# A change to a kernel

A Trainium2 kernel in raw Bass. Each change is traced through the code before it is run; then its result is given, and at the end why.

## The inputs

From the reference program:

~~~python
kernel_name = 'mk_xattn_ffn_d4_seqx_r8_612d60'
~~~

The reference program's inputs, by name, type and shape:

~~~text
x: float32 [8, 128, 128]
ctx_1024: float32 [8, 128, 128]
L0_xattn_wq_w: float32 [128, 128]
L0_xattn_wq_b: float32 [128]
L0_xattn_wk_w: float32 [128, 128]
L0_xattn_wk_b: float32 [128]
L0_xattn_wv_w: float32 [128, 128]
L0_xattn_wv_b: float32 [128]
L0_xattn_wo_w: float32 [128, 128]
L0_xattn_wo_b: float32 [128]
L0_ffn_Wg: float32 [128, 8]
L0_ffn_gamma: float32 [8, 128]
L0_ffn_beta: float32 [8, 128]
L0_ffn_W1: float32 [8, 128, 512]
L0_ffn_b1: float32 [8, 512]
L0_ffn_W2: float32 [8, 512, 128]
L0_ffn_b2: float32 [8, 128]
L1_xattn_Wk: float32 [128, 128]
L1_xattn_bk: float32 [128]
L1_xattn_Wv: float32 [128, 128]
L1_xattn_bv: float32 [128]
L1_xattn_Wq: float32 [16, 128, 128]
L1_xattn_bq: float32 [16, 128]
L1_xattn_Wo: float32 [2048, 128]
L1_xattn_bo: float32 [128]
L1_xattn_Wg: float32 [128, 512]
L1_xattn_bg: float32 [512]
L1_xattn_Wl: float32 [128, 512]
L1_xattn_bl: float32 [512]
L1_xattn_Wm: float32 [512, 128]
L1_xattn_bm: float32 [128]
L1_xattn_g1: float32 [128]
L1_xattn_b1: float32 [128]
L1_xattn_g2: float32 [128]
L1_xattn_b2: float32 [128]
L1_ffn_Wg: float32 [128, 16]
L1_ffn_bg: float32 [16]
L1_ffn_bias: float32 [16]
L1_ffn_W1: float32 [16, 128, 256]
L1_ffn_b1: float32 [16, 256]
L1_ffn_W2: float32 [16, 256, 128]
L1_ffn_b2: float32 [16, 128]
L2_xattn_Wq: float32 [128, 128]
L2_xattn_bq: float32 [128]
L2_xattn_Wk: float32 [128, 128]
L2_xattn_bk: float32 [128]
L2_xattn_Wv: float32 [128, 128]
L2_xattn_bv: float32 [128]
L2_xattn_Wo: float32 [128, 128]
L2_xattn_bo: float32 [128]
L2_ffn_router_w: float32 [8, 128]
L2_ffn_w_gate: float32 [8, 128, 512]
L2_ffn_w_up: float32 [8, 128, 512]
L2_ffn_w_down: float32 [8, 512, 128]
L3_xattn_w_sim: float32 [384]
L3_xattn_b_sim: float32 [1]
L3_xattn_W_qv: float32 [512, 128]
L3_xattn_b_qv: float32 [128]
L3_ffn_router_w: float32 [8, 128]
L3_ffn_router_b: float32 [8]
L3_ffn_w1: float32 [8, 128, 512]
L3_ffn_b1: float32 [8, 512]
L3_ffn_w2: float32 [8, 512, 128]
L3_ffn_b2: float32 [8, 128]
L3_ffn_gamma: float32 [128]
L3_ffn_beta: float32 [128]
~~~

## The kernel

This version passes the check below. Parts that the changes do not touch are left out, as marked.

~~~python
import concourse.bass as bass
from concourse import mybir
from contextlib import ExitStack
NB, P, D = 8, 128, 128
T = NB * P
H = 16
DH = D // H
E0, F0 = 8, 512
E1, F1 = 16, 256
E2, F2 = 8, 512
F3 = 512
FM = 512
# ... lines 13 to 17 left out
    at = 0
# ... lines 19 to 22 left out
_place(COLS, [("bq0", 1), ("bk0", 1), ("gamma0", E0), ("beta0", E0 + 1), ("b1_0", E0 * F0 // P),
              ("bk1", 1), ("bq1", H), ("bg1", FM // P), ("bl1", FM // P), ("b1_1", E1 * F1 // P),
              ("bq2", 1), ("bk2", 1), ("w1s", 1), ("w2s", 1), ("w3s", 1), ("b1_3", F3 // P)])
_place(ROWS, [("bv0", D), ("bo0", D), ("bv1", D), ("bo1", D), ("bm1", D), ("g1", D), ("be1", D),
# ... lines 27 to 37 left out
def pipelined(eng, order, groups, iterations, close):
    for stage, n, back in stages(order, groups, True, False):
        stage(0, n)
    close()
    if iterations > 1:
        with eng.Fori(1, iterations) as it:
            for stage, n, back in stages(order, groups, True, True):
                stage(it - back, n)
            close()
    for stage, n, back in stages(order, groups, False, True):
        stage(iterations - 1, n)
    close()
class Steps:
    def __init__(self, eng, sem):
        self.eng, self.sem, self.n = eng, sem, 0
# ... lines 53 to 60 left out
def build(nc, x_in, ctx_in, ctxT_in, cols_in, rows_in, sq_in, w0_in, w1q_in, w1o_in, w1m_in, w1_in,
# ... lines 62 to 69 left out
    with ctx:
        def sb(name, shape, dt=F32):
            return ctx.enter_context(nc.sbuf_tensor(name, shape, dt))
        def sem(name):
            return ctx.enter_context(nc.semaphore(name))
# ... lines 75 to 80 left out
        iv = sb("values_ctx", [P, NB, D])
        mv = sb("values_state", [P, NB, D])
        xm = iv
# ... lines 84 to 91 left out
        scratch = sb("scratch", [P, 10, 512])
        hT_all = sb("hidden", [P, 2, 4, 512])
        def part(at, **sizes):
            return scratch[:, at:at + 2, :].rearrange("p a (h t) -> p a h t", **sizes)
# ... lines 96 to 105 left out
        qmk = part(2, t=P)
        mva = part(4, t=D)
        heads = part(6, t=D)
        y_wide = scratch[:, 8, :]
        hT = hT_all
        normed = scratch[:, 4:8, :].rearrange("p (s a) t -> p s (a t)", s=2)
# ... lines 112 to 117 left out
        cw_wide = scratch[:, 0:4, :].rearrange("p (s a) t -> p s (a t)", s=2)
# ... lines 119 to 128 left out
        headsT_hi, headsT_lo, headsT_hi32 = h_hi[:, 4:6, :], h_lo[:, 4:6, :], h_hi32[:, 4:6, :]
        wq_hi = (in_hi[:, 1, :], w_hi[:, 1, :])
        wq_lo = (in_lo[:, 1, :], w_lo[:, 1, :])
        wo_hi = (w2_hi[:, :, :].rearrange("p a t -> p (a t)"), h_hi[:, 6:8, :].rearrange("p a t -> p (a t)"))
        wo_lo = (w2_lo[:, :, :].rearrange("p a t -> p (a t)"), h_lo[:, 6:8, :].rearrange("p a t -> p (a t)"))
        def head_part(pair, h):
            return pair[h // 8][:, h % 8 * D:(h % 8 + 1) * D]
        def head_group(raw, k):
            return raw[:, 8 * k:8 * k + 8, :].rearrange("p h d -> p (h d)")
# ... lines 138 to 144 stand in the diff
        mean_var = sb("mean_var", [P, NB, 2])
        var_eps = sb("var_eps", [P, NB])
        rstd = sb("rstd", [P, NB])
        neg_max = sb("neg_max", [P, 8, 4])
        neg_max8 = neg_max[:, :, :].rearrange("p (n a) i -> p n (a i)", a=2)
        UNITS = 2 * NB
        r_wide = sb("inverse_sums_wide", [P, 4, H, DH])
        r_spread = scratch[:, 8:10, :].rearrange("p a t -> p (a t)")
        out_copy = sb("att_unscaled", [D, 2, P])
# ... lines 154 to 180 left out
        def col(name, i=0, n=1):
            at = COLS[name][0] + i
            return cols[:, bass.ds(at, n)] if not isinstance(at, int) else cols[:, at:at + n]
# ... lines 184 to 198 left out
        bank = [banks[i // 2][:, i % 2, :] for i in range(8)]
# ... lines 200 to 217 left out
        dve_steps = sem("dve_steps")
# ... lines 219 to 231 left out
        values_copied = sem("values_copied")
# ... lines 233 to 242 left out
        v_ready = [sem("v_ready_plain"), sem("v_ready_pruned")]
        out_done = [sem("out_done_plain"), sem("out_done_pruned")]
        out_copied = [sem("out_copied_plain"), sem("out_copied_pruned")]
        sums_done = sem("sums_done")
        ranked_read = sem("ranked_read")
        kept_ready = sem("kept_ready")
        keptT_done = sem("keptT_done")
        v_kept_ready = sem("v_kept_ready")
        y_attn_done = sem("y_attn_done")
# ... lines 252 to 257 stand in the diff
        wide_probsT_ready = sem("wide_probsT_ready")
        qmk_ready = sem("qmk_ready")
        self_w_ready = sem("self_w_ready")
        mva_ready = sem("mva_ready")
        pv_done = sem("pv_done")
        heads_ready = sem("heads_ready")
        headsT_done = sem("headsT_done")
        headsT_ready = sem("headsT_ready")
        wo_done = sem("wo_done")
        router_done = sem("router_done")
# ... lines 268 to 342 left out
        class FFN:
            def __init__(self, experts, width, gated, first, bias, up_bias):
                self.E, self.FC, self.gated = experts, width // P, gated
                self.first, self.bias, self.up_bias = first, bias, up_bias
# ... lines 347 to 367 left out
        class Experts(FFN):
            def __init__(self, experts, width, gated, first, bias, before, cw_rows):
                super().__init__(experts, width, gated, first, bias, None)
# ... lines 371 to 535 left out
        def _(pool):
            st = Steps(pool, pool_steps)
            pool.memset(ident[:, :], 0.0).then_inc(st.sem, st.one())
            pool.memset(head_mask[:, :], 1.0).then_inc(st.sem, st.one())
            pool.memset(neg_half[:, :], -0.5).then_inc(st.sem, st.one())
            pool.memset(ones[:, :], 1.0).then_inc(st.sem, st.one())
# ... lines 542 to 545 left out
            pool.affine_select(out=ident[:, :], in_=ident[:, :], compare_op=ALU.not_equal,
# ... lines 547 to 574 left out
            def narrow_attention(prune):
                def spread_queries_keys(it, n):
# ... lines 577 to 582 left out
                    for masked, keys in ((k_mask_hi, in_hi), (k_mask_lo, in_lo)):
                        pool.tensor_tensor(masked[:, at, :, :],
                                           keys[:, 0, tok][:, None, :].broadcast_to([D, 4, P]),
                                           head_mask[:, :, None].broadcast_to([D, 4, P]), ALU.mult)\
                            .then_inc(st.sem, st.one())
                    if n % 8 == 0:
                        pool.wait_ge(queries_ready, 2 * prune + n // 8 + 1)
                    pool.tensor_copy(q_b_hi[:, at, :], qT[:, tok]).then_inc(st.sem, st.one())
                    pool.wait_ge(st.sem, st.n)
                    pool.tensor_tensor(q_b_lo[:, at, :], qT[:, tok], q_b_hi[:, at, :],
                                       ALU.subtract).then_inc(qk_ready[prune], 1)
                def spread_values(it, n):
                    if n % 8 == 0:
                        pool.wait_ge(values_copied, 2 * prune + n // 8 + 1)
                    if prune and n >= 4:
                        pool.wait_ge(v_kept_ready, n // 4)
                    elif n >= 4:
                        pool.wait_ge(out_done[prune], n // 2 - 1)
                    four = [P, 4, 4, 32]
                    v_b = iv[:, n // 2, :].rearrange("p (j c) -> p j c", j=4)
                    pool.tensor_tensor(v_wide[:, n // 2 % 2, :, :].rearrange("p (j i) c -> p j i c", j=4),
                                       v_b[:, :, None, :].broadcast_to(four),
                                       slot_mask[:, None, :, :].broadcast_to(four), ALU.mult)\
                        .then_inc(v_ready[prune], 1)
                def widen(it, n):
                    pool.wait_ge(inverse_ready[prune], n + 1)
                    if prune and n >= 8:
# ... lines 610 to 614 left out
                def add_bias(it, n):
                    pool.tensor_tensor(x[:, :, :], x[:, :, :], row_b("bo2" if prune else "bo0"), ALU.add)\
                        .then_inc(x_bias_ready, 1)
                batches = range(0, UNITS, 2)
                if prune:
                    pipelined(pool, [(spread_queries_keys, batches, 0), (add_bias, (0,), 3),
# ... lines 621 to 623 left out
                else:
                    pipelined(pool, [(spread_queries_keys, batches, 0), (add_bias, (0,), 5),
# ... lines 626 to 689 left out
            def mlp_rows():
                pool.wait_ge(rows_wanted, 1)
                pool.sem_inc(rows_wanted, -1)
                pool.tensor_tensor(mv[:, :, :], xm[:, :, :], row_b("bm1"), ALU.add).then_inc(rows_added, 1)
                pool.tensor_tensor(x[:, :, :], x[:, :, :], row_b("be2"), ALU.add).then_inc(rows_added, 1)
# ... lines 695 to 703 left out
            def wide_attention():
                def self_products(it, n):
                    if n % 16 == 0:
                        pool.wait_ge(keys_ready, 3 + n // 16)
                    pool.wait_ge(qh_ready, n + 1)
                    tok = slice(n // 16 * 512, n // 16 * 512 + 512)
                    pool.tensor_tensor(scratch[:, 2 + n % 2, :], scratch[:, n % 2, :], qT[:, tok], ALU.mult)\
# ... lines 711 to 719 left out
                def add_row(it, n):
                    four = slice(0, 4) if n == 9 else slice(4, 8)
                    pool.tensor_tensor(xn[:, four, :], xn[:, four, :],
                                       row("bo1")[:, None, :].broadcast_to([P, 4, D]), ALU.add)\
# ... lines 724 to 742 left out
                pipelined(pool, [(lambda it, n: inverse_roots((0,)), (15,), 12), (self_values, range(32), 4),
# ... lines 744 to 761 left out
            pool.memset(scratch[:, 8:10, :], 0.0).then_inc(st.sem, st.one())
# ... lines 763 to 777 left out
        def _(act):
            st = Steps(act, act_steps)
            def evacuate_transposed(dst, also=(), split=False, at=0):
                for half in range(2):
# ... lines 782 to 784 left out
                    act.activation(dst[:, tokens], bank[at + half][:, :], ACT.Copy).then_inc(st.sem, st.one())
                    if split:
                        act.activation(in_hi[:, 0, tokens], bank[at + half][:, :], ACT.Copy)\
# ... lines 788 to 795 left out
            def enter_halves(f, begun=False):
                def take(half):
# ... lines 798 to 801 left out
                    act.activation(in_hi[:, 0, tokens], source, ACT.Copy).then_inc(st.sem, st.one())
                    act.activation(xnT[:, tokens], source, ACT.Copy).then_inc(st.sem, st.one())
# ... lines 804 to 809 left out
            def enter_narrow(prune):
                for half in range(2):
                    tokens = slice(half * 512, (half + 1) * 512)
                    act.wait_ge(keys_projected, 2 * prune + half + 1)
                    act.activation(in_hi[:, 0, tokens], bank[2 + half][:, :], ACT.Identity,
                                   bias=col("bk2" if prune else "bk0")).then_inc(keys_rounded, 1)
                for half in range(2):
# ... lines 817 to 819 left out
                    act.activation(xnT[:, tokens], bank[half][:, :], ACT.Copy).then_inc(feat_ready, 1)
            def narrow_attention(prune):
                def exps(it, n):
                    act.wait_ge(neg_max_ready[prune], n + 1)
                    for i in range(8):
                        h = 8 * (n % 2) + i
                        act.activation(prob[:, n // 2 % 2, h, :], b8(n % (2 if prune else 3))[:, i, :], ACT.Exp,
                                       bias=neg_max8[:, n % 4, i:i + 1],
                                       accum_out=z[:, n // 2 % 2, h:h + 1]).then_inc(exps_done[prune], 1)
                def copy_first(it, n):
                    act.wait_ge(first_turned[prune], n + 1)
                    h = 8 * (n % 2)
                    act.activation(probT_all[n // 4 % 2][:, n // 2 % 2, h:h + 4, :], b4(6), ACT.Copy)\
                        .then_inc(first_copied[prune], 1)
                if prune:
                    pipelined(act, [(exps, range(UNITS), 1), (copy_first, range(UNITS), 2)], UNITS, 1, st.close)
                else:
                    pipelined(act, [(exps, range(UNITS), 1)], UNITS, 1, st.close)
            def round_heads():
                act.wait_ge(w1_attn_loaded, 32)
                for raw, hi in ((wq1, wq_hi), (wo1, wo_hi)):
                    for k in range(2):
                        act.activation(hi[k], head_group(raw, k), ACT.Copy).then_inc(attn_rounded, 1)
            def evacuate_context_keys():
                for half in range(2):
                    act.wait_ge(projected_act, half + 1)
                    act.activation(kT[:, half * 512:(half + 1) * 512], bank[2 + half][:, :], ACT.Identity,
                                   bias=col("bk1")).then_inc(keys_ready, 1)
            def evacuate_state_keys(it, half):
                act.wait_ge(projected_act, half + 3)
                act.activation(qT[:, half * 512:(half + 1) * 512], bank[2 + half][:, :], ACT.Identity,
                               bias=col("bk1")).then_inc(keys_ready, 1)
            def take_tokens(it, half):
                act.wait_ge(transposed, 1)
                act.sem_inc(transposed, -1)
                tokens = slice(half * 512, (half + 1) * 512)
                act.activation(xnT[:, tokens], bank[4 + half][:, :], ACT.Copy).then_inc(feat_ready, 1)
# ... lines 857 to 862 stand in the diff
                        .then_inc(wide_probsT_ready, 1)
                def round_headsT(it, n):
                    act.wait_ge(headsT_done, n + 1)
                    act.activation(headsT_hi[:, n % 2, :], bank[5][:, :], ACT.Copy).then_inc(headsT_hi_ready, 1)
                def copy_sums(it, n):
                    act.wait_ge(wo_done, 1 + n // 16)
                    act.activation(y_wide, bank[6][:, :], ACT.Copy).then_inc(y_copied, 1)
                def exps(it, n):
                    act.wait_ge(wide_max_ready, n + 1)
                    for i in range(4):
                        act.activation(prob[:, 0, 4 * (n % 2) + i, :], b4(1 + n % 2)[:, i, :],
                                       ACT.Exp, bias=neg_max[:, n % 8, i:i + 1], scale=SC1,
                                       accum_out=z[:, 0, 4 * (n % 2) + i:4 * (n % 2) + i + 1])\
                            .then_inc(wide_probs_ready, 1)
                    act.activation(self_exp[:, n % 2, :], self_arg[:, n % 2, :], ACT.Exp)\
                        .then_inc(wide_probs_ready, 1)
# ... lines 879 to 884 stand in the diff
                act.wait_ge(gap_ready, 1)
                act.sem_inc(gap_ready, -1)
                act.activation(gap_exp[:, :], gap[:, :], ACT.Exp).then_inc(gap_exp_ready, 1)
            def ffn(f, enter=True, begun=False):
                tokens_in = enter_halves(f, begun) if enter else None
                def hidden(i, n):
                    half, e = n % 2, 2 * i + n // 2
                    for fc in range(f.FC):
                        if tokens_in and isinstance(i, int) and i == 0 and (n, fc) == f.second_half_at():
# ... lines 894 to 896 left out
                        kw = {"bias": col(f.bias, e * f.FC + fc)} if f.bias else {}
# ... lines 898 to 903 left out
            def mixed(f):
                tokens_in = enter_halves(f)
                def first_layer(s, fc):
# ... lines 907 to 910 left out
                    kw = {"bias": col(f.bias, e * f.FC + fc)} if f.bias else {}
                    act.activation(h_full[:, j, :], bank[f.hidden_bank(s, fc)][:, :], f.first, **kw)\
                        .then_inc(first_ready, 1)
                def high_part(s, fc):
                    j = f.slot(s, fc)
                    act.wait_ge(weighted_ready, f.weighted_count(s, fc))
                    if f.gated:
                        act.activation(h_hi[:, j, :], bank[f.up_bank(s, fc)][:, :], ACT.Copy).then_inc(hi_ready, 1)
# ... lines 919 to 925 left out
                def round_first(e):
# ... lines 927 to 930 left out
                    act.activation(w_hi[:, e % 2, n], w_in[:, n], ACT.Copy).then_inc(w1_rounded, 1)
                def round_second(e):
# ... lines 933 to 937 left out
                    act.activation(w2_hi[:, e % 2, n], w_out[:, e % 2, n], ACT.Copy).then_inc(w2_rounded, 1)
                def copy_weights():
                    for half in range(2):
                        act.wait_ge(cw_turned, f.at["turned"] + half + 1)
                        act.activation(cwT[0:f.E, half * 512:(half + 1) * 512],
                                       bank[f.turned[half]][0:f.E, :], ACT.Copy).then_inc(cw_rows_ready, 1)
# ... lines 944 to 976 left out
                for half in range(2):
                    act.wait_ge(outputs_done, f.outputs_count(f.steps - 2 + half))
                    act.activation(y_feat[:, 4 * half:4 * half + 4, :], b4(f.sums[half]), ACT.Copy)\
# ... lines 980 to 983 left out
            for dst, half, at, done in ((xnT, 0, 4, feat_ready), (kT, 0, 6, feat_ready_dve),
# ... lines 985 to 987 left out
                act.activation(dst[:, half * 512:(half + 1) * 512], bank[at][:, :], ACT.Copy).then_inc(done, 1)
# ... lines 989 to 991 left out
            take_tokens(0, 0)
            evacuate_state_keys(0, 0)
# ... lines 994 to 1001 left out
            for g in range(2):
                act.wait_ge(x3_neg, 1)
                act.sem_inc(x3_neg, -1)
                for i in range(4):
                    b = 4 * g + i
                    act.activation(prob[:, 0, b, :], b4(g)[:, i, :], ACT.Exp,
                                   bias=neg_max[:, g, i:i + 1], accum_out=z[:, 0, b:b + 1])\
# ... lines 1009 to 1013 left out
            act.activation(batt2[:, :], batt[:, :], ACT.Exp, bias=bstat[:, 0:1],
# ... lines 1015 to 1019 left out
        def _(pe):
            def mm(o, l, rh, start=True, stop=True, **kw):
                return pe.matmul(o, l, rh, start=start, stop=stop, **kw)
            def transpose_half(half, src, at):
                pe.wait_ge(norm_tok_ready, 1)
                pe.sem_inc(norm_tok_ready, -1)
                for i in range(4):
                    t = pe.transpose(b4(at)[:, i, :], src[:, 4 * half + i, :], ident[:, :])
# ... lines 1028 to 1031 left out
            def project(weight, src, at, halves=(0, 1), done=projected):
                for half in halves:
                    mm(bank[at + half][:, :], weight, src[:, half * 512:(half + 1) * 512])\
                        .then_inc(done, 1)
            def project_tok(weight, src, at, halves=(0, 1)):
                for b in range(4 * halves[0], 4 * halves[-1] + 4):
                    m = mm(b4(at + b // 4)[:, b % 4, :], src[:, b * P:(b + 1) * P], weight)
                    if b % 4 == 3:
                        m.then_inc(projected, 1)
            def split_products(o, left, right, start, stop):
                mm(o, left(LOW), right(HIGH), start=start, stop=False)
                mm(o, left(HIGH), right(LOW), start=False, stop=False)
                return mm(o, left(HIGH), right(HIGH), start=False, stop=stop)
            def attention_output(prune, weight, half, at):
                pe.wait_ge(out_copied[prune], (2 if prune else 4) * (half + 1))
                for i in range(4):
                    b = 4 * half + i
                    m = mm(b4(at)[:, i, :], attT[:, b * P:(b + 1) * P], weight)
                m.then_inc(y_attn_done, 1)
            def narrow_attention(prune):
# ... lines 1052 to 1054 left out
                def scores(it, n):
# ... lines 1056 to 1058 left out
                    if n == 2 and not prune:
                        pe.wait_ge(values_copied, 2)
# ... lines 1061 to 1065 left out
                    for left, right in ((q_b_lo, k_mask_hi), (q_b_hi, k_mask_lo), (q_b_hi, k_mask_hi)):
                        for g in range(2):
                            p = slice(32 * (2 * (n % 2) + g), 32 * (2 * (n % 2) + g) + 32)
                            m = mm(banks[n % slots][:, g, :], left[p, at, :],
# ... lines 1070 to 1072 left out
                def turn(it, n):
# ... lines 1074 to 1078 left out
                    for part, done in ((0, first_turned), (1, second_turned)):
# ... lines 1080 to 1083 left out
                        for i in range(4):
                            t = pe.transpose(b4(6 + part)[:, i, :],
                                             prob[:, n // 2 % 2, 8 * (n % 2) + 4 * part + i, :], ident[:, :])
                        t.then_inc(done[prune], 1)
                def head_outputs(o, source, turned, at):
                    for i in range(4):
                        for j in range(4):
                            h = 4 * j + i
                            m = mm(o[32 * j:32 * j + 32, :], source[:, at, h, :], turned[:, at, h, :],
                                   start=(i == 0), stop=(i == 3))
                    return m
                def values(it, n):
                    pe.wait_ge(inverse_wide_ready[prune], n + 1)
                    pe.wait_ge(v_ready[prune], n // 2 + 1)
                    pe.wait_ge(second_copied[prune], n + 1)
                    at = n // 2 % 2
                    pe.transpose(bank[7][:, 256:256 + P],
                                 r_wide[:, n // 2 % 4, :, :].rearrange("p h d -> p (h d)"), ident[:, :])
                    head_outputs(bank[7][:, 0:P], v_wide, probT_all[0], at).then_inc(out_done[prune], 1)
                def column_sums(it, n):
                    pe.wait_ge(inverse_ready[prune], n + 1)
                    if n == 0:
                        pe.wait_ge(values_copied, 4)
                    elif n % 4 == 0 and n >= 8:
                        pe.wait_ge(out_copied[prune], n // 4 - 1)
                    for i in range(8):
                        own = slice(32 * (i % 4), 32 * (i % 4) + 32)
                        m = mm(bank[4 + n // 4 % 2][own, 0:P], inverse_column(n, i),
                               prob[:, n // 2 % 2, 8 * (n % 2) + i, :],
                               start=(n % 4 == 0 and i < 4), stop=(n % 4 == 3 and i >= 4))
                    m.then_inc(sums_done, 1)
                def turn_kept(it, n):
                    pe.wait_ge(kept_ready, n // 4 + 1)
                    pe.transpose(bank[4 + n // 4 % 2][:, P:2 * P], kept[:, :], ident[:, :])\
                        .then_inc(keptT_done, 1)
                def values_kept(it, n):
# ... lines 1120 to 1124 left out
                    for at in range(2):
                        pe.transpose(out_bank[:, at * P:at * P + P],
                                     r_wide[:, n // 4 % 2 * 2 + at, :, :].rearrange("p h d -> p (h d)"), ident[:, :])
# ... lines 1128 to 1139 left out
                if prune:
                    pipelined(pe, [(scores, range(UNITS), 0), (rest_queries, (0,), 0),
# ... lines 1142 to 1145 left out
                else:
                    pipelined(pe, [(scores, range(UNITS), 0), (rest_queries, (0,), 0),
                                   (values, range(1, UNITS, 2), 3), (turn, range(UNITS), 2),
                                   (first_output, (0,), 17)], UNITS, 1, lambda: None)
            def wide_attention():
                def queries(it, n):
                    h, tokens = n % 16, slice(n // 16 * 512, n // 16 * 512 + 512)
                    if n % 16 == 0:
                        pe.wait_ge(input_ready, 1)
                        pe.sem_inc(input_ready, -1)
                    if n == 0:
                        pe.wait_ge(attn_split, 1)
                    elif n == 8:
                        pe.wait_ge(attn_split, 3)
                    split_products(bank[0][:, :], lambda part: head_part((wq_lo, wq_hi)[part], h),
                                   lambda part: (in_lo, in_hi)[part][:, 0, tokens], True, True)\
                        .then_inc(heads_q_done, 1)
                def turn_state(it, n):
                    transpose_half(1, xn, 5)
                def state_rest(it, n):
                    pe.wait_ge(feat_ready, 1)
                    pe.sem_inc(feat_ready, -1)
                    project(w("wk1"), xnT, 2, (1,), projected_act)
                    project_tok(w("wv1"), xnT, 4, (0,))
                    pe.wait_ge(keys_ready, 4)
                    project_tok(w("wv1"), xnT, 4, (1,))
                def self_scores(it, n):
                    if n > 0:
# ... lines 1174 to 1182 stand in the diff
                        b = n // 16 * 4 + i
                        mm(b4(1 + n % 2)[:, i, :], qh[:, n % 2, i, :], kT[:, b * P:(b + 1) * P])
                def turn(it, n):
                    pe.wait_ge(wide_probs_ready, 5 * (n + 1))
                    if n == 20:
                        pe.wait_ge(y_read, 1)
                    for i in range(4):
                        t = pe.transpose(b4(3)[:, i, :], prob[:, 0, 4 * (n % 2) + i, :], ident[:, :])
                    t.then_inc(wide_probsT_done, 1)
                def values(it, n):
# ... lines 1193 to 1195 left out
                    for i in range(4):
                        m = mm(b4(4)[:, i, :], probT[:, 0, 4 * (n % 2) + i, :], iv[:, n // 16 * 4 + i, :])
                    m.then_inc(pv_done, 1)
                def turn_heads(it, n):
                    pe.wait_ge(heads_ready, 4 * (n + 1))
                    for i in range(4):
                        t = pe.transpose(b4(5)[:, i, :], heads[:, n % 2, i, :], ident[:, :])
# ... lines 1203 to 1215 left out
                    if h == H - 1:
                        m.then_inc(wo_done, 1)
                def turn_sums(it, n):
                    pe.wait_ge(y_copied, 1 + n // 16)
                    for i in range(4):
                        t = pe.transpose(b4(3)[:, i, :], y_wide[:, i * P:(i + 1) * P], ident[:, :])
                    t.then_inc(y_turned, 1)
                def enter_mlp(it, n):
                    pe.wait_ge(wide_max_ready, 32)
# ... lines 1225 to 1230 stand in the diff
                for b in range(NB):
                    m = mm(bank[at][:, b * experts:(b + 1) * experts], src[:, b * P:(b + 1) * P], weight)
                m.then_inc(router_done, 1)
            def turn_weights(experts):
                pe.wait_ge(cw_ready, 1)
                pe.sem_inc(cw_ready, -1)
                pe.wait_ge(logits_read, 1)
                pe.sem_inc(logits_read, -1)
                pe.wait_ge(y_free, 3)
                pe.sem_inc(y_free, -2)
                for b in range(NB):
                    t = pe.transpose(b4(4 + b // 4)[0:experts, b % 4, :], cw[:, b, 0:experts], ident[:, :])
                t.then_inc(cwT_done, 1)
            def bias_products(b2, experts):
# ... lines 1245 to 1249 left out
                for b in range(NB):
                    m = mm(b4(4 + b // 4)[:, b % 4, :], cwT[0:experts, b * P:(b + 1) * P], b2[0:experts, :])
                m.then_inc(bias_done, 1)
            def ffn(f, b2=None, source=None, router=None):
# ... lines 1254 to 1284 left out
                def output(i, n):
# ... lines 1286 to 1293 left out
                    for t in range(4):
                        tokens = slice(t * P, (t + 1) * P)
                        for fc in range(f.FC):
                            m = mm(b4(f.output_bank(n))[:, t, :], hT[:, half, fc, tokens], f.w2(sub, fc),
# ... lines 1298 to 1331 left out
            def mixed(f, b2, source, router):
# ... lines 1333 to 1373 left out
                def turn_weights():
# ... lines 1375 to 1378 left out
                    for half in range(2):
                        if f.gated and half == 1:
                            pe.wait_ge(outputs_read, f.read_count(0))
                        for i in range(4):
                            t = pe.transpose(b4(f.turned[half])[0:f.E, i, :], cw[:, 4 * half + i, 0:f.E],
                                             ident[:, :])
                        t.then_inc(cw_turned, 1)
                def plain_output(s):
# ... lines 1387 to 1400 left out
                    for t in range(4):
                        for fc in range(f.FC):
                            m = mm(b4(f.plain_banks[s])[:, t, :], h_full[:, f.slot(s, fc), t * P:(t + 1) * P],
                                   f.w2(sub, fc), start=(fc == 0), stop=(fc == f.FC - 1))
                    m.then_inc(outputs_done, 1)
                def output(s):
# ... lines 1407 to 1414 left out
                    if opening and b2:
                        pe.wait_ge(b2_loaded, 32)
                        mm(o, b2[0:f.E, :], cwT[0:f.E, half * 512:(half + 1) * 512], start=True, stop=False)
                        opening = False
                    for fc in range(f.FC):
                        w2 = slice(fc * D, (fc + 1) * D)
                        pe.wait_ge(hi_ready, f.hi_count(s, fc))
                        mm(o, w2_lo[:, e % 2, w2], h_hi[:, f.slot(s, fc), :], start=opening, stop=False)
                        opening = False
                        mm(o, w2_hi[:, e % 2, w2], h_hi[:, f.slot(s, fc), :], start=False, stop=False)
                    order = range(4) if f.gated else (1, 0)
                    for fc in order:
# ... lines 1427 to 1431 left out
                        m = mm(o, w2_hi[:, e % 2, w2], h_lo[:, f.slot(s, fc), :], start=False,
# ... lines 1433 to 1447 left out
                for half in range(2):
                    pe.wait_ge(sums_ready, f.at["sums"] + half + 1)
                    for i in range(4):
                        t = pe.transpose(b4(half)[:, i, :], y_feat[:, 4 * half + i, :], ident[:, :])
# ... lines 1452 to 1480 left out
            ffn(mlp1, None, iv)
# ... lines 1482 to 1497 left out
            for b in range(NB):
                m = mm(b4(b // 4)[:, b % 4, :], qT[:, b * P:(b + 1) * P], ctxT[:, b * P:(b + 1) * P])
                if b % 4 == 3:
                    m.then_inc(x3_sims, 1)
            for b in range(NB):
                m = mm(bank[2][:, b:b + 1], xnT[:, b * P:(b + 1) * P], col("w1s"))
            m.then_inc(x3_own, 1)
            pe.wait_ge(ctx_tok_loaded, 16)
            for g in range(2):
                pe.wait_ge(x3_prob, 1)
                pe.sem_inc(x3_prob, -1)
                for i in range(4):
                    t = pe.transpose(b4(4 + g)[:, i, :], prob[:, 0, 4 * g + i, :], ident[:, :])
# ... lines 1511 to 1513 left out
            pe.transpose(bank[3][0:NB, 0:P], m_sim[:, :], ident[:, :]).then_inc(x3_mT, 1)
            def project_features(banks, features):
                for b in range(NB):
                    t = slice(b * P, (b + 1) * P)
                    for i in features:
                        m = mm(b4(banks + b // 4)[:, b % 4, :], feats[i][:, t], w("wqv", i * D, D),
# ... lines 1520 to 1524 left out
            for g in range(2):
                pe.wait_ge(x3_te, 1)
                pe.sem_inc(x3_te, -1)
                for i in range(4):
                    m = mm(b4(6 + g)[:, i, :], ctx_tok[:, 4 * g + i, :], probT[:, 0, 4 * g + i, :])
# ... lines 1530 to 1532 left out
            pe.transpose(bank[3][:, 256:256 + NB], batt[:, :], ident[0:NB, 0:NB]).then_inc(x3_bT, 1)
            pe.wait_ge(x3_bTe, 1)
            pe.sem_inc(x3_bTe, -1)
            for b in range(NB):
                m = mm(bank[2][:, 16 + b:17 + b], xn[:, b, :], batt_col[:, b:b + 1])
# ... lines 1538 to 1545 left out
        def _(dve):
            st = Steps(dve, dve_steps)
            def norm_stats(half, src, eps):
# ... lines 1549 to 1557 left out
                dve.tensor_scalar(var_eps[:, four], mean_var[:, four, 1], eps, None, ALU.add)\
# ... lines 1559 to 1561 left out
            def norm_apply(half, src, dst, give=None, gamma=None, shift=None, meanwhile=None):
# ... lines 1563 to 1573 left out
                for b in batches:
                    if gamma:
                        dve.scalar_tensor_tensor(dst[:, b, :], src[:, b, :], rstd[:, b:b + 1], shift(b),
                                                 ALU.mult, ALU.add).then_inc(st.sem, st.one())
# ... lines 1578 to 1591 left out
            def add_row_to_x(name):
                dve.tensor_tensor(x[:, :, :], x[:, :, :], row_b(name), ALU.add).then_inc(st.sem, st.one())
# ... lines 1594 to 1596 left out
            def copy_queries(prune, half):
                dve.wait_ge(projected, 1)
                dve.sem_inc(projected, -1)
                dve.tensor_scalar(qT[:, half * 512:(half + 1) * 512], bank[6 + half][:, :],
                                  col("bq2" if prune else "bq0"), SC0, ALU.add, ALU.mult)\
                    .then_inc(queries_ready, 1)
            def split_keys(prune):
                for half in range(2):
                    tokens = slice(half * 512, (half + 1) * 512)
                    dve.wait_ge(keys_rounded, 2 * prune + half + 1)
                    dve.scalar_tensor_tensor(in_lo[:, 0, tokens], bank[2 + half][:, :],
                                             col("bk2" if prune else "bk0"), in_hi[:, 0, tokens],
                                             ALU.add, ALU.subtract).then_inc(keys_split, 1)
            def copy_values(dst, at, bias, done=None):
                for half in range(2):
                    dve.wait_ge(projected, 1)
                    dve.sem_inc(projected, -1)
                    token, count = (done, 1) if done else (st.sem, st.one())
                    dve.tensor_tensor(dst[:, 4 * half:4 * half + 4, :], b4(at + half),
                                      row(bias)[:, None, :].broadcast_to([P, 4, D]), ALU.add)\
                        .then_inc(token, count)
            def attention_output(half, at):
# ... lines 1619 to 1624 left out
                dve.tensor_tensor(part, part, b4(at), ALU.add).then_inc(st.sem, st.one())
                norm_stats(half, x, 1e-5)
            def narrow_attention(prune):
                def maxima(it, n):
# ... lines 1629 to 1651 left out
                def scale_out(it, n):
                    dve.wait_ge(out_done[prune], n // 2 + 1)
                    at = n // 2 % 2
                    dve.tensor_copy(out_copy[:, at, :], bank[7][:, 0:P]).then_inc(st.sem, st.one())
                    dve.wait_ge(st.sem, st.n)
                    dve.tensor_tensor(attT[:, n // 2 * P:n // 2 * P + P], out_copy[:, at, :],
                                      bank[7][:, 256:256 + P], ALU.mult).then_inc(out_copied[prune], 1)
                def scale_kept(it, n):
                    dve.wait_ge(out_done[prune], n // 4 + 1)
                    out_bank = bank[4 + n // 4 % 2]
                    both = out_copy[:, :, :].rearrange("p b t -> p (b t)")
# ... lines 1663 to 1706 left out
                if prune:
                    pipelined(dve, [(pad, (0,), 0), (inverse_sums, range(UNITS), 2), (maxima, range(UNITS), 0),
                                    (rest_queries, (0,), 0), (copy_second, range(UNITS), 2),
                                    (keep_values, last, 4), (first_output, (0,), 19), (scale_kept, last, 5),
                                    (rank_first, last, 2),
                                    (rank_second, last, 3)], UNITS, 1, st.close)
                else:
                    pipelined(dve, [(inverse_sums, range(UNITS), 2), (maxima, range(UNITS), 0),
                                    (rest_queries, (0,), 0), (scale_out, range(1, UNITS, 2), 3),
                                    (copy_both, range(UNITS), 2), (first_output, (0,), 17)], UNITS, 1, st.close)
# ... lines 1717 to 1726 stand in the diff
                        dve.sem_inc(projected, -1)
                        dve.tensor_tensor(mv[:, 4 * half:4 * half + 4, :], b4(4 + half),
                                          row("bv1")[:, None, :].broadcast_to([P, 4, D]), ALU.add)\
                            .then_inc(state_values_ready, 1)
                def second_tokens(it, n):
                    split_input(1)
                def low_headsT(it, n):
                    dve.wait_ge(headsT_hi_ready, n + 1)
# ... lines 1735 to 1744 stand in the diff
                    dve.tensor_scalar(neg_max[:, n % 8, :], m, -SC1, None, ALU.mult).then_inc(st.sem, st.one())
                    dve.wait_ge(st.sem, st.n)
                    dve.scalar_tensor_tensor(self_arg[:, n % 2, :], own, SC1, neg_max[:, n % 8, :],
                                             ALU.mult, ALU.add).then_inc(wide_max_ready, 1)
                def weights(it, n):
                    dve.wait_ge(wide_probs_ready, 5 * (n + 1))
                    four = slice(4 * (n % 2), 4 * (n % 2) + 4)
                    total, inv = z[:, 1, four], r[:, 0, 4 * (n % 4):4 * (n % 4) + 4]
                    dve.tensor_tensor(total, z[:, 0, four], self_exp[:, n % 2, :], ALU.add)\
# ... lines 1754 to 1759 left out
                def heads_out(it, n):
                    dve.wait_ge(mva_ready, n + 1)
                    dve.wait_ge(pv_done, n + 1)
                    for i in range(4):
                        dve.scalar_tensor_tensor(heads[:, n % 2, i, :], b4(4)[:, i, :],
                                                 r[:, 0, 4 * (n % 4) + i:4 * (n % 4) + i + 1],
                                                 mva[:, n % 2, i, :], ALU.mult, ALU.add)\
                            .then_inc(heads_ready, 1)
                def residual(it, n):
# ... lines 1769 to 1773 left out
                    dve.tensor_tensor(att[:, four, :], xn[:, four, :], b4(3), ALU.add).then_inc(y_read, 1)
# ... lines 1775 to 1780 left out
                def variance(it, n):
# ... lines 1782 to 1785 left out
                    dve.tensor_scalar(var_eps[:, 0:4], mean_var[:, 0:4, 1], 1e-6, None, ALU.add)\
# ... lines 1787 to 1792 left out
                def scale(it, b):
                    dve.wait_ge(st.sem, st.n)
                    if b == 0:
                        dve.wait_ge(rstd_ready, 1)
                        dve.sem_inc(rstd_ready, -1)
                    for i in (b, b + 1):
                        dve.scalar_tensor_tensor(xm[:, i, :], att[:, i, :], rstd[:, i:i + 1], row("be1"),
                                                 ALU.mult, ALU.add).then_inc(st.sem, st.one())
                    if b == 2:
                        dve.wait_ge(st.sem, st.n)
# ... lines 1803 to 1809 stand in the diff
                                (scale, (0, 2), 30)], 32, 1, st.close)
            def route(experts, biases, give=(), at=7):
                dve.wait_ge(router_done, 1)
                dve.sem_inc(router_done, -1)
                lg = logits[:, :, 0:experts]
                dve.tensor_copy(lg, bank[at][:, 0:NB * experts].rearrange("p (b e) -> p b e", b=NB))\
                    .then_inc(st.sem, st.one())
                dve.wait_ge(st.sem, st.n)
                dve.sem_inc(logits_read, 1)
                for bias in biases:
                    dve.wait_ge(st.sem, st.n)
                    dve.tensor_tensor(lg, lg, row(bias)[:, None, :].broadcast_to([P, NB, experts]), ALU.add)\
# ... lines 1822 to 1837 left out
                dve.tensor_scalar(w_a[:, :], gap_exp[:, :], 1.0, None, ALU.add).then_inc(st.sem, st.one())
# ... lines 1839 to 1854 left out
                dve.tensor_tensor(cw[:, :, 0:experts], cw[:, :, 0:experts], cw_b[:, :, 0:experts], ALU.add)\
# ... lines 1856 to 1868 left out
            def add_biases():
                dve.wait_ge(bias_done, 1)
                dve.sem_inc(bias_done, -1)
                for half in range(2):
                    part = x[:, 4 * half:4 * half + 4, :]
                    dve.tensor_tensor(part, part, b4(4 + half), ALU.add).then_inc(st.sem, st.one())
# ... lines 1875 to 1882 left out
            def scaled_input(e, sub, halves=(0, 1)):
                for half in halves:
                    tokens = slice(half * 512, (half + 1) * 512)
                    for part in (in_hi, normed):
                        dve.tensor_scalar(part[:, sub, tokens], kT[:, tokens], col("gamma0", e),
                                          col("beta0", e), ALU.mult, ALU.add).then_inc(st.sem, st.one())
# ... lines 1889 to 1891 left out
            def ffn(f, finish, between={}, before_last=None):
                def gate(half, fc):
# ... lines 1894 to 1896 left out
                    dve.scalar_tensor_tensor(h, up, col(f.up_bias, fc), h, ALU.add, ALU.mult)\
# ... lines 1898 to 1922 left out
            def combine(e, n, ps):
                for t in range(4):
                    b = 4 * (n % 2) + t
                    dve.scalar_tensor_tensor(x[:, b, :], ps[:, t, :], cw[:, b, bass.ds(e, 1)],
                                             x[:, b, :], ALU.mult, ALU.add).then_inc(st.sem, st.one())
            def mixed(f, biases):
# ... lines 1929 to 1933 left out
                def weigh(s, fc):
# ... lines 1935 to 1940 left out
                    else:
# ... lines 1942 to 1945 left out
                        dve.scalar_tensor_tensor(h if fc == 0 else source, source, col(f.bias, e * f.FC + fc),
                                                 cw_wide[:, e % 2, half * 512:(half + 1) * 512],
                                                 ALU.add, ALU.mult).then_inc(weighted_ready, 1)
# ... lines 1949 to 1987 left out
            def add_sums(half):
# ... lines 1989 to 1991 left out
                dve.tensor_tensor(x[:, f_half, :], x[:, f_half, :], b4(half), ALU.add)\
                    .then_inc(st.sem, st.one())
                dve.wait_ge(st.sem, st.n)
            def residual_into(dst):
                def finish(e, n, ps):
                    part = dst[:, 4 * n:4 * n + 4, :]
                    dve.tensor_tensor(part, part, ps, ALU.add).then_inc(st.sem, st.one())
# ... lines 1999 to 2007 left out
            copy_values(iv, 4, "bv0", values_copied)
# ... lines 2009 to 2021 left out
            def weights0():
                route(E0, [], give=[cw_ready])
                dve.tensor_tensor(cw_sum[:, :], w_a[:, :], w_b[:, :], ALU.add).then_inc(st.sem, st.one())
                dve.wait_ge(st.sem, st.n)
                for b in range(NB):
                    dve.scalar_tensor_tensor(x[:, b, :], xn[:, b, :], cw_sum[:, b:b + 1], x[:, b, :],
                                             ALU.mult, ALU.add).then_inc(st.sem, st.one())
                dve.wait_ge(st.sem, st.n)
            def last_half():
                add_biases()
                norm_stats(0, x, 1e-5)
            ffn(ffn0, combine, {0: weights0, 2: lambda: copy_weights(E0)}, last_half)
            dve.wait_ge(input_ready, 2)
            dve.sem_inc(input_ready, -2)
            norm_apply(0, x, xn, norm_tok_ready)
            norm_stats(1, x, 1e-5)
            split_input(0)
            norm_apply(1, x, xn, norm_tok_ready)
            copy_values(iv, 6, "bv1")
            wide_attention()
            mlp_norm(1)
            dve.sem_inc(rows_wanted, 1)
            def first_block_norm(gate):
                norm_stats(0, mv, 1e-6)
                gate(1, 0)
                def gates():
                    gate(1, 1)
                    gate(1, 2)
                norm_apply(0, mv, x, None, "g2", x_of, gates)
                gate(1, 3)
                norm_stats(0, x, 1e-5)
# ... lines 2053 to 2069 left out
            copy_values(iv, 4, "bv2", values_copied)
# ... lines 2071 to 2080 left out
            def add_features(banks):
                dve.wait_ge(st.sem, st.n)
                for half in range(2):
# ... lines 2084 to 2086 left out
                    dve.tensor_tensor(part, part, b4(banks + half), ALU.add).then_inc(st.sem, st.one())
# ... lines 2088 to 2092 left out
            dve.tensor_scalar(qT[:, :], xnT[:, :], col("w3s"), col("w2s"), ALU.mult, ALU.add)\
# ... lines 2094 to 2118 left out
            dve.tensor_tensor(m_sim[:, :], m_sim[:, :], bank[2][:, 0:NB], ALU.add)\
                .then_inc(st.sem, st.one())
            dve.wait_ge(st.sem, st.n)
            dve.tensor_scalar(m_sim[:, :], m_sim[:, :], row("bsim"), None, ALU.add)\
# ... lines 2123 to 2173 left out
            dve.tensor_tensor(mv[:, :, :], xn[:, :, :], row_b("b2_3"), ALU.add).then_inc(st.sem, st.one())
# ... lines 2175 to 2232 left out
~~~

## The check

Each version is built for the chip and then run in the instruction-level simulator with its race detector on. The run must end, and the outputs must be finite and agree with the reference within bounds. A version can fail by a data race, a semaphore race, a deadlock, NaN or inf, wrong values, a read of memory that it has not written, or a refusal by the build. The simulator fills memory that was never written with NaN and refuses most reads of bytes that still belong to an earlier tile.

## Change 1, to the kernel above

~~~diff
--- before.py
+++ after.py
@@ -138,7 +138,7 @@
         b2_0 = sb("b2_0", [E0, D])
         b2_1 = sb("b2_1", [E1, D])
         ident = sb("identity", [P, P])
-        ones = sb("ones", [P, 1])
+        ones = sb("ones", [P, 32])
         neg_half = sb("neg_half", [P, NB])
         expert_no = sb("expert_number", [P, E1])
         stats = sb("stats", [P, NB, 6])
@@ -252,6 +252,8 @@
         heads_q_done = sem("heads_q_done")
         qh_ready = sem("qh_ready")
         wide_scores_done = sem("wide_scores_done")
+        self_rows_done = sem("self_rows_done")
+        self_rows_copied = sem("self_rows_copied")
         wide_max_ready = sem("wide_max_ready")
         wide_probs_ready = sem("wide_probs_ready")
         wide_probsT_done = sem("wide_probsT_done")
@@ -857,6 +859,13 @@
                 act.activation(in_hi[:, 0, tokens], bank[4 + half][:, :], ACT.Copy)\
                     .then_inc(input_hi_ready, 1)
             def wide_attention():
+                def queries(it, n):
+                    act.wait_ge(heads_q_done, n + 1)
+                    act.activation(scratch[:, n % 2, :], bank[0][:, :], ACT.Identity, bias=col("bq1", n % 16))\
+                        .then_inc(qh_ready, 1)
+                def copy_self(it, n):
+                    act.wait_ge(self_rows_done, n + 1)
+                    act.activation(out_copy[:, n % 2, :], bank[7][:, 0:P], ACT.Copy).then_inc(self_rows_copied, 1)
                 def copy_probsT(it, n):
                     act.wait_ge(wide_probsT_done, n + 1)
                     act.activation(probT[:, 0, 4 * (n % 2):4 * (n % 2) + 4, :], b4(3), ACT.Copy)\
@@ -879,6 +888,7 @@
                 def enter_mlp(it, n):
                     enter_halves(mlp1)
                 pipelined(act, [(take_tokens, (1,), 0), (evacuate_state_keys, (1,), 0), (enter_mlp, (0,), 35),
+                                (queries, range(32), 0), (copy_self, range(32), 1),
                                 (round_headsT, range(32), 5), (copy_probsT, range(32), 3),
                                 (exps, range(32), 2), (copy_sums, (15, 31), 6)], 32, 1, st.close)
             def router_exp():
@@ -1174,9 +1184,12 @@
                         pe.wait_ge(wide_max_ready, n)
                     pe.wait_ge(qmk_ready, n + 1)
                     for i in range(4):
-                        at = 4 * (n % 2) + i
-                        m = mm(bank[7][:, at:at + 1], qmk[:, n % 2, i, :], ones[:, :])
-                    m.then_inc(wide_scores_done, 1)
+                        m = mm(bank[7][32 * i:32 * i + 32, 0:P], ones[:, :], qmk[:, n % 2, i, :])
+                    m.then_inc(self_rows_done, 1)
+                def turn_self(it, n):
+                    pe.wait_ge(self_rows_copied, n + 1)
+                    pe.transpose(bank[7][:, 256:256 + P], out_copy[:, n % 2, :], ident[:, :])\
+                        .then_inc(wide_scores_done, 1)
                 def scores(it, n):
                     pe.wait_ge(qh_ready, n + 1)
                     for i in range(4):
@@ -1225,6 +1238,7 @@
                     transpose_half(0, iv, mlp1.entry_bank(0))
                 pipelined(pe, [(queries, range(32), 0), (turn_state, (0,), 0), (self_scores, range(32), 1),
                                (output, range(32), 6), (turn_heads, range(32), 4), (values, range(32), 3),
+                               (turn_self, range(32), 1),
                                (turn_sums, (15, 31), 7), (turn, range(32), 2), (scores, range(32), 0),
                                (state_rest, (0,), 1), (enter_mlp, (0,), 34)], 32, 1, lambda: None)
             def route(weight, experts, src, at=7):
@@ -1717,10 +1731,6 @@
             def mlp_norm(half, *args):
                 norm_half(half, att, xm, 1e-6, norm_tok_ready, "g1", lambda b: row("be1"), *args)
             def wide_attention():
-                def queries(it, n):
-                    dve.wait_ge(heads_q_done, n + 1)
-                    dve.tensor_scalar(scratch[:, n % 2, :], bank[0][:, :], col("bq1", n % 16), None, ALU.add)\
-                        .then_inc(qh_ready, 1)
                 def state_values(it, n):
                     for half in range(2):
                         dve.wait_ge(projected, 1)
@@ -1735,10 +1745,11 @@
                     dve.tensor_tensor(headsT_lo[:, n % 2, :], bank[5][:, :], headsT_hi32[:, n % 2, :],
                                       ALU.subtract).then_inc(headsT_ready, 1)
                 def maxima(it, n):
-                    dve.wait_ge(wide_scores_done, n + 1)
-                    own = bank[7][:, 4 * (n % 2):4 * (n % 2) + 4]
+                    dve.wait_ge(self_rows_done, n + 1)
+                    own = bank[7][:, 256:256 + P:32]
                     m = row_max[:, n % 2, :]
                     dve.tensor_reduce(m, b4(1 + n % 2), X_AX, ALU.max).then_inc(st.sem, st.one())
+                    dve.wait_ge(wide_scores_done, n + 1)
                     dve.wait_ge(st.sem, st.n)
                     dve.tensor_tensor(m, m, own, ALU.max).then_inc(st.sem, st.one())
                     dve.wait_ge(st.sem, st.n)
@@ -1803,7 +1814,7 @@
                         dve.sem_inc(norm_tok_ready, 1)
                 st.close()
                 pipelined(dve, [(low_headsT, range(32), 5), (heads_out, range(32), 4), (weights, range(32), 3),
-                                (queries, range(32), 0), (state_values, (0,), 2), (maxima, range(32), 1),
+                                (state_values, (0,), 2), (maxima, range(32), 1),
                                 (second_tokens, (0,), 2), (residual, (15, 31), 7),
                                 (lambda it, n: split_input(0), (0,), 37),
                                 (statistics, (0, 2), 23), (variance, (0,), 26), (centre, (0, 2), 27),
~~~

### Trace

1. The hunks in order.
- `ones` grows from [P,1] to [P,32], which is 124 bytes more per partition.
- Two semaphores are added, `self_rows_done` and `self_rows_copied`.
- ACT gains `queries` (bank 0 to `scratch[:, n%2]`, `qh_ready`) and `copy_self` (bank 7 columns 0:128 to `out_copy[:, n%2]`).
- The ACT list places both after `take_tokens`, `evacuate_state_keys` and `enter_mlp`.
- PE `self_scores` now writes four 32-row groups of bank 7. The new `turn_self` transposes into bank 7 columns 256:384 and increments `wide_scores_done`.
- The PE list gains `turn_self` with back 1.
- DVE loses `queries`. `maxima` waits on `self_rows_done`, then on `wide_scores_done`, and reads `bank[7][:, 256:256 + P:32]`.
- The DVE list drops `queries`.

2. Are the new matmul operands legal and of the right value? The stationary `ones[:, :]` is [128,32], the moving `qmk[:, n % 2, i, :]` is [128,128], and the output is 32 partitions by 128 columns at start 0, 32, 64 or 96. Row group i therefore holds the sums over d of the i-th block of 128 tokens, repeated 32 times. The memset `pool.memset(ones[:, :], 1.0)` covers the wider tile. After the transpose, column c of 256:384 holds row c of the copy, so columns 256, 288, 320 and 352 hold the sums of the four 128-token blocks. The slice gives [P,4], matching `m`. DVE takes one PSUM input in `tensor_tensor(m, m, own)`. In the unchanged `scalar_tensor_tensor`, `own` is likewise the only PSUM tensor. The values hold.

3. Do the start flags spoil a neighbour in bank 7? Each of the four matmuls uses start=True in its own quadrant, and the transpose overwrites other columns. The Trainium skill's PSUM page says `first_mm` clears bits and not data. Nothing accumulates here, so the bit state does no harm.

4. Bank 7 inside the loop: can `self_scores(n)` overwrite rows still being copied? For n > 0 it waits `wide_max_ready` n. That comes from `maxima(n-1)`, after `wide_scores_done` n, after `turn_self(n-1)`, after `self_rows_copied` n. ACT has finished its read and DVE has finished with `own`. The same chain releases `out_copy`. For n=1, 16 and 31 it holds alike.

5. `scratch[:, n%2]` and bank 0 inside the loop. ACT `queries(n)` waits `heads_q_done` n+1, from PE slot n. PE reached it after `scores(n-1)`, and after `self_scores(n-2)` in slot n-1 had waited `qmk_ready` n-1. So both Pool and PE are finished with slot n-2. Bank 0 is free because `scores(n-1)` waited `qh_ready` n, which marks its read. Reuse is ordered.

6. What did the removed DVE `queries` carry besides the bias? On DVE it stood after `copy_values(iv, 6, "bv1")`, which reads banks 6 and 7. Formerly `qh_ready` 1, then `qmk_ready` 1, then PE `self_scores(0)`, implied that this bank 7 read was finished. Now `qh_ready` 1 comes from ACT. `copy_values` without `done` increments only `st.sem`, DVE's own steps, and the first printed cross-engine signal in DVE's `wide_attention` is `wide_max_ready` from `maxima(0)`, which itself needs `self_rows_done` 1. The printed lines leave the first write of bank 7 unordered against DVE's read of the context values. Whether the two meet in time depends on the lengths of the two chains. This is a possible race.

7. Issue order in the first slots. The body of `stages` is left out. PE's list needs `queries(n)` before `scores(n)` at the same back, so the list order within a slot is taken as the run order, with item n run in slot n + back.
- ACT slot 0: `queries(0)` waits `heads_q_done` 1, served by PE slot 0.
- PE slot 0: `queries(0)`, `turn_state(0)`, `scores(0)` with `qh_ready` 1. These are served.
- ACT slot 1, in list order: `take_tokens(1)`, `evacuate_state_keys(1)`, then `queries(1)`, then `copy_self(0)`.
- PE slot 1: `queries(1)`, `self_scores(0)`, `turn_self(0)`, `scores(1)`, then `state_rest`, which is (0,) with back 1.

8. Can ACT pass `evacuate_state_keys(1)`? It does `act.wait_ge(projected_act, half + 3)` with half = 1, so it needs 4. `evacuate_context_keys` waits for 1 and 2, and `evacuate_state_keys(0, 0)` waits for 3. The fourth increment is `project(w("wk1"), xnT, 2, (1,), projected_act)` in `state_rest`. That stage first waits `feat_ready`, given by ACT `take_tokens(1)`, which precedes the evacuation and passes since `turn_state` ran in slot 0.

9. Does PE reach `state_rest`? Before it in slot 1, `turn_self(0)` waits `self_rows_copied` 1. That is ACT `copy_self(0)`, which stands behind `evacuate_state_keys(1)` in ACT's queue. PE stops there. Even past it, `scores(1)` waits `qh_ready` 2 from ACT `queries(1)`, also behind the evacuation. ACT waits for PE's fourth `projected_act`, and PE waits for ACT's copy. Before the change, `qh_ready` came from DVE, independent of ACT's evacuation, and `turn_self` did not exist.

10. Could another engine break the ring? Only ACT increments `self_rows_copied` in the printed lines, and `queries` is gone from DVE. Half 1 of the state keys cannot be projected elsewhere, since its `xnT` half is written by `take_tokens(1)` in that same slot. DVE passes `self_rows_done` 1 in `maxima(0)`, then stays at `wide_scores_done` 1. Pool waits for `qh_ready` 2. All engines stop.

11. Would later slots have held? In slot n of the steady run, ACT `copy_self(n-1)` needs only PE `self_scores(n-1)`, issued before `turn_self(n-1)`. `round_headsT`, `copy_probsT` and `exps` look back to work already issued. The trouble is confined to slot 1.

12. Weighing: the values, operands and steady-state reuse are sound. The lost order on bank 7 at n = 0 is a real weakness that a detector may name first, because `self_scores(0)` runs before the stop. The ring in slot 1 between `evacuate_state_keys(1)` on ACT and `turn_self(0)` / `scores(1)` ahead of `state_rest` on PE closes on every schedule. The forecast is a deadlock, with the bank 7 race as the alternative.

Verdict before the run: it deadlocks (chance of passing: 4 in 100).

### Result

The version failed with a data race.

~~~text
PsumBankConflict: PSUM bank conflict (core 0): PE WRITE(banks3) and the earlier DVE READ(banks3) both use PSUM bank 7, partitions 0-31, and nothing orders them: the earlier instruction is DVE instruction #353 and engine PE is only synchronized with DVE instructions through #351.
Prior Instruction I-8342 : DVE TensorTensor out=[dt.float32@values_ctx_set+512:[[1024, 128], [1, 512]]] in=[dt.float32@banks3_set+512:[[1024, 128], [1, 512]], dt.float32@rows_set+256:[[1953, 128], [0, 4], [1, 128]]] op=AluOpType.add  update:S[dve_steps]++1
Current Instruction I-3975 :  PE Matmult wait:S[qmk_ready]>=1 out=[dt.float32@banks3_set+512:[[1024, 32], [1, 128]]] in=[dt.float32@scratch_set+1024:[[5120, 128], [1, 128]], dt.float32@ones_set:[[32, 128], [1, 32]]] start_tensor_calc=True stop_tensor_calc=True tile_size=(128, 32) tile_position=(0, 0) 
~~~

## Trying a fix

Step 6 found the race: DVE #353 is the second `copy_values(iv, 6, "bv1")` read of bank 7, PE knows only #351, and `self_scores(0)` waits `qmk_ready` 1. Steps 8 to 10 found the slot 1 ring hidden behind it. A read signal and a later `evacuate_state_keys` cure both.

~~~diff
--- before.py
+++ after.py
@@ -253,4 +253,5 @@
         qh_ready = sem("qh_ready")
         wide_scores_done = sem("wide_scores_done")
+        context_values_read = sem("context_values_read")
         self_rows_done = sem("self_rows_done")
         self_rows_copied = sem("self_rows_copied")
@@ -888,6 +889,7 @@
                 def enter_mlp(it, n):
                     enter_halves(mlp1)
-                pipelined(act, [(take_tokens, (1,), 0), (evacuate_state_keys, (1,), 0), (enter_mlp, (0,), 35),
+                pipelined(act, [(take_tokens, (1,), 0), (enter_mlp, (0,), 35),
                                 (queries, range(32), 0), (copy_self, range(32), 1),
+                                (evacuate_state_keys, (1,), 0),
                                 (round_headsT, range(32), 5), (copy_probsT, range(32), 3),
                                 (exps, range(32), 2), (copy_sums, (15, 31), 6)], 32, 1, st.close)
@@ -1183,4 +1185,6 @@
                     if n > 0:
                         pe.wait_ge(wide_max_ready, n)
+                    else:
+                        pe.wait_ge(context_values_read, 1)
                     pe.wait_ge(qmk_ready, n + 1)
                     for i in range(4):
@@ -2050,4 +2054,6 @@
             norm_apply(1, x, xn, norm_tok_ready)
             copy_values(iv, 6, "bv1")
+            dve.wait_ge(st.sem, st.n)
+            dve.sem_inc(context_values_read, 1)
             wide_attention()
             mlp_norm(1)
~~~

DVE signals only after both reads complete, and PE waits for that before its first bank 7 write. In slot 1, ACT now serves `queries(1)` and `copy_self(0)` before waiting for `projected_act` 4, so PE reaches `state_rest`. The new DVE signal precedes its loop and depends on no later PE stage. The remaining risk is an ordering formerly carried by DVE's `qh_ready` to a left-out line; the printed chains show none, so a pass is likely. Chance of passing: 80 in 100.

The patched version passed the check.

The run confirms that the two patches together pass; neither was run alone, and the patched version was not run on a chip. The patch cures the fault and keeps change 1 whole. It adds a DVE wait for the copy before `wide_attention`, and gives up ACT's earlier place for `evacuate_state_keys(1)`. In the cause, "second `copy_values(iv, 6, "bv1")` read of bank 7" is loose: the first half reads bank 6, and only the second reads bank 7.

## Why change 1 failed

The deciding rule, in the message, is order per bank and partition group. Disjoint bytes would not help. Before change 1, `qh_ready` came from DVE `queries`, queued behind the copy; its increment told PE that the read was over, directly at the `qh_ready` wait of `scores(0)` and again through `qmk_ready`.

The PSUM page says accesses by two engines that meet in one bank and quadrant raise `PSUM_COLLISION`, and the reader mostly gets wrong data. Whether the two meet in time on a chip was not run.

The trace in hindsight. Step 6 found the exact pair, then weakened it: "Whether the two meet in time depends on the lengths of the two chains. This is a possible race." The missing order alone is enough for the check, so this fault is certain.

Step 12 ranked the deadlock first, although it notes that "`self_scores(0)` runs before the stop". PE's list puts `self_scores` ahead of `turn_self`. PE thus issues the conflicting write before it reaches the ring, and the checker reports there.

The ring of steps 8 to 10 follows from the printed lists under step 7's slot order, but no run showed it. The patched version lacks it: on ACT, `queries` and `copy_self` stand before `evacuate_state_keys`.

To carry over. When a stage moves to another engine, list the earlier work of the old engine that its semaphore also proved finished, above all at the first trip, where a loop wait is skipped. An unordered pair issued before a deadlock's stopping point can be reported first.
